# A change to a kernel

A Trainium2 kernel in raw Bass. Each change is traced through the code before it is run; then its result is given, and at the end why.

## The inputs

From the reference program:

~~~python
kernel_name = 'mk_adaln_attn_ffn_d1_seqx_r8_47c608'
~~~

The reference program's inputs, by name, type and shape:

~~~text
x: float32 [64, 32, 512]
itok_Bx16_0_63: int32 [64, 16]
itok_B_207_1644: int32 [64]
itok_B_0_30: int32 [64]
L0_cond_Wq: float32 [4096, 512]
L0_cond_Wk: float32 [1024, 512]
L0_cond_Wv: float32 [1024, 512]
L0_cond_Wo: float32 [512, 4096]
L0_cond_q_norm_w: float32 [128]
L0_cond_k_norm_w: float32 [128]
L0_cond_k_cache: float32 [64, 32, 8, 128]
L0_cond_v_cache: float32 [64, 32, 8, 128]
L0_attn_w_qkv: float32 [6144, 512]
L0_attn_w_dense: float32 [512, 4096]
L0_cond2_weights: float32 [32, 32, 32]
L0_ffn_W_base: float32 [512, 512]
L0_ffn_b_base: float32 [512]
L0_ffn_W_gate: float32 [8, 512]
L0_ffn_A: float32 [8, 16, 512]
L0_ffn_B: float32 [8, 512, 16]
~~~

## The kernel

This version passes the check below. Parts that the changes do not touch are left out, as marked.

~~~python
import math
from contextlib import ExitStack
import numpy as np
import concourse.bass as bass
from concourse import mybir
F32 = mybir.dt.float32
F32R = mybir.dt.float32r
BF16 = mybir.dt.bfloat16
I32 = mybir.dt.int32
ACT = mybir.ActivationFunctionType
ALU = mybir.AluOpType
AX = mybir.AxisListType
B, S, HID = 64, 32, 512
TOK = B * S
P = 128
D, HQ, HK = 128, 32, 8
G = HQ // HK
PAGES, PSIZE, NPP = 64, 32, 16
# ... lines 19 to 21 left out
SEQ = P // S
# ... lines 23 to 25 left out
E, R = 8, 16
# ... lines 27 to 37 left out
def cached_loads(nc, c, scratch):
    k_pool = c["k_pool"][:, :].rearrange("p (a n) -> p a n", a=PAGES)
# ... lines 40 to 44 left out
    def gather_k(pool, b, slot):
        for half in range(2):
# ... lines 47 to 50 left out
            for k in range(NPP // 2):
                m = pool.tensor_copy(k_slots[slot][:, first + k, :], k_pool[:, bass.ds(page[k], 1), :].rearrange("p o n -> p (o n)"))
        m.then_inc(c["k_gathered"], 1)
    c.update(load_q=load_q, load_k_own=load_k_own, gather_k=gather_k)
def stage1(nc, c, a, scratch):
    UN = TILES // 2
    VU = UN
    RU = 2 * UN
    QM = HK * NT * G
    QN = HK * NT
    POOL_PIECES = 8
    with ExitStack() as opened:
        hold = opened.enter_context
        k_pool = c["k_pool"]
        quarter = PAGES // 4 * HK * PSIZE
        x_raw = k_pool[:, 0:quarter].rearrange("p (s k n) -> p s k n", s=2, k=KC)
        rot = k_pool[:, 0:quarter].rearrange("p (z b g s) -> p z b g s", z=2, g=G, s=S)
        rot_rows = k_pool[:, 0:quarter].rearrange("p (z b n) -> p z b n", z=2, n=GS)
        tab_cos = k_pool[:, quarter:quarter + TOK]
        tab_sin = k_pool[:, quarter + TOK:quarter + 2 * TOK]
        sq = k_pool[:, 3 * quarter:4 * quarter].rearrange("p (z g n) -> p z g n", z=2, g=G)
        tab_k = k_pool[:, 2 * quarter:3 * quarter].rearrange("p (t k d) -> p k t d", k=2, d=D)
        early = k_pool[:, 3 * quarter:4 * quarter]
        x_hi = hold(nc.sbuf_tensor("x_hi", [P, KC, TOK], F32R))
        x_lo = hold(nc.sbuf_tensor("x_lo", [P, KC, TOK], F32R))
        early_tiles = c["early_tiles"]
        w_raw, turning, by_cos, by_sin, squares = (early_tiles[k] for k in ("w_raw", "turning", "by_cos", "by_sin", "squares"))
        w_hi = [early_tiles["w_hi0"], hold(nc.sbuf_tensor("w_hi1", [P, KC * 512], F32R))]
        w_lo = [early_tiles["w_lo0"], hold(nc.sbuf_tensor("w_lo1", [P, KC * 512], F32R))]
        turned = hold(nc.sbuf_tensor("turned", [P, 2, 1024], F32))
        sums = hold(nc.sbuf_tensor("sums", [P, HK + 2, TILES * G], F32))
        root = hold(nc.sbuf_tensor("root", [P, 2 * UN, 8], F32))
        nw = hold(nc.sbuf_tensor("nw", [P, 4, 8], F32))
        eps = hold(nc.sbuf_tensor("eps", [P, 1], F32))
        ones = hold(nc.sbuf_tensor("ones", [P, S], F32))
        w_cols = hold(nc.sbuf_tensor("w_cols", [P, 2], F32))
        ps_proj = hold(nc.psum_tensor("ps_proj", [P, 2, 2, 512], F32))
        ps_turn = hold(nc.psum_tensor("ps_turn", [P, 2, 2, 512], F32))
        x_loaded = [hold(nc.semaphore(f"x_loaded{k}")) for k in range(2)]
        x_piece = [hold(nc.semaphore(f"x_piece{t}")) for t in range(NT)]
        w_piece = [hold(nc.semaphore(f"w_piece{q}")) for q in range(KC)]
        x_hi_piece = hold(nc.semaphore("x_hi_piece"))
        x_lo_piece = hold(nc.semaphore("x_lo_piece"))
        w_lo_piece = hold(nc.semaphore("w_lo_piece"))
        x_hi_done = hold(nc.semaphore("x_hi_done"))
        x_lo_done = hold(nc.semaphore("x_lo_done"))
        w_loaded = hold(nc.semaphore("w_loaded"))
        w_hi_done = hold(nc.semaphore("w_hi_done"))
        w_lo_done = hold(nc.semaphore("w_lo_done"))
        proj_done = hold(nc.semaphore("proj_done"))
        proj_free = hold(nc.semaphore("proj_free"))
        squared = hold(nc.semaphore("squared"))
        root_done = hold(nc.semaphore("root_done"))
        dve_step = hold(nc.semaphore("dve_step"))
        halves_done = hold(nc.semaphore("halves_done"))
        rotated = hold(nc.semaphore("rotated"))
        turn_done = hold(nc.semaphore("turn_done"))
        turned_done = hold(nc.semaphore("turned_done"))
        store_free = [hold(nc.semaphore(f"store{k}_free")) for k in range(2)]
        v_copied = hold(nc.semaphore("v_copied"))
        eps_set = hold(nc.semaphore("eps_set"))
        const_loaded = hold(nc.semaphore("const_loaded"))
        pos_ready = hold(nc.semaphore("pos_ready"))
        sines = hold(nc.semaphore("sines"))
        tables_done = hold(nc.semaphore("tables_done"))
        ident_step = hold(nc.semaphore("ident_step"))
        own_set = hold(nc.semaphore("own_set"))
        tab_ready = hold(nc.semaphore("tab_ready"))
        tab_turned = hold(nc.semaphore("tab_turned"))
        tab_copied = hold(nc.semaphore("tab_copied"))
        q_done = hold(nc.semaphore("q_done"))
        q_free = hold(nc.semaphore("q_free"))
        q_squared = hold(nc.semaphore("q_squared"))
        q_sin_done = hold(nc.semaphore("q_sin_done"))
        q_rotated = hold(nc.semaphore("q_rotated"))
        q_sums_done = hold(nc.semaphore("q_sums_done"))
        q_sums_turned = hold(nc.semaphore("q_sums_turned"))
        q_sums_kept = hold(nc.semaphore("q_sums_kept"))
        q_store_free = [hold(nc.semaphore(f"q_store{k}_free")) for k in range(2)]
        q_root_done = hold(nc.semaphore("q_root_done"))
        q_inv_step = hold(nc.semaphore("q_inv_step"))
        q_inv_done = hold(nc.semaphore("q_inv_done"))
        q_scale_done = hold(nc.semaphore("q_scale_done"))
        block = hold(nc.Block())
        angle = turning[:, 0, :].rearrange("p (t f) -> p t f", f=HALF)
        turns = turning[:, 1, :].rearrange("p (t f) -> p t f", f=HALF)
        sin_t = by_cos[:, :].rearrange("p (t f) -> p t f", f=HALF)
        cos_t = by_sin[:, :].rearrange("p (t f) -> p t f", f=HALF)
        key_i = early[:, 0:L].bitcast(I32)
        freq = early[:, 512:512 + HALF]
        half_rows = slice(0, HALF), slice(HALF, D)
        swapped = [turning[:, k // 2, k % 2 * 512:(k % 2 + 1) * 512] for k in range(4)]
        bank = [ps_proj[:, k // 2, k % 2, :] for k in range(4)]
        tab_bank = [ps_turn[:, k // 2, k % 2, :] for k in range(4)]
        sums_rows = turned[:, 0, 0:512]
        wk_row = early[:, 768:896]
        len_i = early[:, 1024:1024 + TILES].bitcast(I32)
# ... lines 148 to 157 stand in the diff
                sp.sem_inc(store_free[k], 16)
                sp.sem_inc(q_store_free[k], 16)
            def load_x(span):
                src = a["xT"][:, span * SPAN:(span + 1) * SPAN].rearrange("(k p) n -> p k n", p=P)
                sp.dma_start(x_raw[:, span % 2, :, :], src).then_inc(x_loaded[span % 2], 16)
            def load_x_piece(t):
                src = a["xT"][:, t * P:(t + 1) * P].rearrange("(k p) n -> p k n", p=P)
                sp.dma_start(x_raw[:, 0, :, t * P:(t + 1) * P], src).then_inc(x_piece[t], 16)
            load_x_piece(0)
            for q in range(KC):
                part = slice(q * 512, (q + 1) * 512)
                sp.dma_start(w_raw[:, part], a["w1"][0][:, part]).then_inc(w_piece[q], 16)
            for t in range(1, NT):
                load_x_piece(t)
            load_x(1)
            sp.dma_start(freq, a["freq"].to_broadcast([P, HALF])).then_inc(const_loaded, 16)
            sp.dma_start(w_cols[:, :], a["qw_cols"]).then_inc(const_loaded, 16)
            sp.dma_start(wk_row, a["kw"].to_broadcast([P, D])).then_inc(const_loaded, 16)
            for s in range(SEQ):
                r = slice(s * S, (s + 1) * S)
                sp.dma_start(len_i[r, :], a["lens_t"][s:s + 1, :].to_broadcast([S, TILES])).then_inc(const_loaded, 16)
                sp.dma_start(c["subj"][r, :], a["subj_t"][s:s + 1, :].to_broadcast([S, TILES])).then_inc(const_loaded, 16)
            sp.dma_start(c["len_all"][:, :], a["lens"].to_broadcast([P, B])).then_inc(const_loaded, 16)
            sp.dma_start(c["table"][0:1, :], a["table"]).then_inc(const_loaded, 16)
            sp.wait_ge(x_lo_piece, NT)
            load_x(2)
            sp.wait_ge(x_lo_done, 1)
            load_x(3)
            def load_pool(part, piece, pieces):
                size = quarter // pieces
                first = part * quarter + piece * size
                cols = slice(first, first + size)
                sp.dma_start(k_pool[:, cols], a["kpool"][:, cols]).then_inc(c["pool_loaded"], 16)
            def next_w(blk):
                if isinstance(blk, int) and blk == 0:
                    sp.wait_ge(w_lo_piece, KC)
                else:
                    sp.wait_ge(w_lo_done, blk)
                sp.dma_start(w_raw[:, :], a["w1"][bass.ds(blk + 1, 1)].rearrange("o p n -> p (o n)")).then_inc(w_loaded, 16)
            def store_v(u, half, done):
                sp.wait_ge(v_copied, done)
                for h in range(2):
                    dst = scratch["v_pages"][u * 2:u * 2 + 2, half * 2 + h, :, :, :].rearrange("t q s n -> (q s) t n")
                    src = turned[:, u % 2, :].rearrange("p (t h n) -> p t h n", t=2, h=2)[:, :, h, :]
                    sp.dma_start(dst, src).then_inc(store_free[u % 2], 16)
            def q_block(i, cb):
                blk = i * 2 + cb
                next_w(blk + 1)
                for span in range(NT):
                    sp.wait_ge(q_rotated, blk * (NT * G) + span * G + G + 2)
# ... lines 208 to 220 stand in the diff
                    src = turned[:, u % 2, :].rearrange("p (b n) -> p b n", n=GS)
                    dst = scratch["kT"][b0:b0 + 2 * SEQ, :, cb, :].rearrange("b p n -> p b n")
                    sp.dma_start(dst, src).then_inc(store_free[u % 2], 16)
# ... lines 224 to 232 stand in the diff
            with sp.Fori(0, 4) as i:
                for cb in range(2):
                    q_block(i, cb)
            for cb in range(2):
                k_block(cb)
            sp.wait_ge(rotated, RU + 1)
            for u in range(UN):
                store_v(u, 1, UN + u + 1)
                if u < 4:
                    for k in range(2):
                        load_pool(2, 2 * u + k, POOL_PIECES)
            for k in range(2):
                sp.wait_ge(store_free[k], 16 + 16 * (VU + RU // 2 + UN))
            sp.wait_ge(const_loaded, 16 * (5 + 2 * SEQ))
        @block.gpsimd
        def _(pool):
            pool.memset(c["ident"][:, :], 0.0).then_inc(ident_step, 1)
            for s in range(SEQ):
                pool.wait_ge(ident_step, s + 1)
                pool.iota(c["tok_i"][s * S:(s + 1) * S, :], pattern=[[0, 1]], base=0, channel_multiplier=1).then_inc(ident_step, 1)
            pool.wait_ge(ident_step, SEQ + 1)
            pool.iota(key_i[:, :], pattern=[[1, L]], base=0, channel_multiplier=0).then_inc(ident_step, 1)
            pool.wait_ge(ident_step, SEQ + 2)
            pool.affine_select(out=c["ident"][:, :], in_=c["ident"][:, :], compare_op=ALU.not_equal, fill=1.0,
                               base=0, pattern=[[-1, P]], channel_multiplier=1).then_inc(ident_step, 1)
            pool.memset(ones[:, :], 1.0).then_inc(ident_step, 1)
            pool.sem_inc(q_sums_kept, 1)
            kept = q_sums.rearrange("p (h b) -> p h b", h=HK)
            with pool.Fori(0, 4) as i:
                for cb in range(2):
                    for span in range(NT):
# ... lines 264 to 275 stand in the diff
                pool.wait_ge(q_store_free[k], 16 + 16 * HK * NT // 2)
# ... lines 277 to 282 stand in the diff
        def _(act):
            act.sem_inc(turned_done, 2)
            act.sem_inc(squared, 1)
            def x_high_piece(t):
                toks = slice(t * P, (t + 1) * P)
                act.wait_ge(x_piece[t], 16)
                act.activation(x_hi[:, :, toks], x_raw[:, 0, :, toks], ACT.Copy).then_inc(x_hi_piece, 1)
            def x_high(span):
                toks = slice(span * SPAN, (span + 1) * SPAN)
                act.wait_ge(x_loaded[span % 2], 16 * ((span + 1) // 2))
                act.activation(x_hi[:, :, toks], x_raw[:, span % 2, :, :], ACT.Copy).then_inc(x_hi_done, 1)
            def split(slot, load, q):
                part = slice(q * 512, (q + 1) * 512)
                if isinstance(load, int) and load == 0:
                    act.wait_ge(w_piece[q], 16)
                elif q == 0:
                    act.wait_ge(w_loaded, load * 16)
                act.activation(w_hi[slot][:, part], w_raw[:, part], ACT.Copy).then_inc(w_hi_done, 1)
            def squares_of(r, blk, u):
                act.wait_ge(proj_done, r + VU + 1)
                act.wait_ge(squared, r + 1)
                for t in range(2):
                    for g in range(G):
                        col = (2 * u + t) * G + g
                        m = act.activation(squares[:, t * G + g, :], ps_proj[:, u % 2, t, g * D:(g + 1) * D], ACT.Square,
                                           accum_out=sums[:, bass.ds(blk, 1), col:col + 1].rearrange("p o n -> p (o n)"))
                m.then_inc(squared, 1)
            def root_of(cb, u):
                r = cb * UN + u
                act.wait_ge(squared, r + 2)
                act.activation(root[:, cb * UN + u, :], sums[:, HK + cb, u * 8:(u + 1) * 8], ACT.Sqrt, bias=eps[:, 0:1], scale=1.0 / D).then_inc(root_done, 1)
            def turn_copy(r, half, u):
                act.wait_ge(turn_done, r + 3)
                act.wait_ge(store_free[u % 2], half * 16 + 16)
                for t in range(2):
                    src = ps_turn[:, u % 2, t, :].rearrange("p (g b s) -> p g b s", g=G, b=SEQ)
                    dst = turned[:, u % 2, t * 512:(t + 1) * 512].rearrange("p (b g s) -> p g b s", g=G, b=SEQ)
                    m = act.activation(dst, src, ACT.Copy)
                m.then_inc(turned_done, 1)
            def v_copy(n, u, stores):
                act.wait_ge(proj_done, n + 1)
                act.wait_ge(store_free[u % 2], stores * 16 + 16)
                for t in range(2):
                    m = act.activation(turned[:, u % 2, t * 512:(t + 1) * 512], ps_proj[:, u % 2, t, :], ACT.Copy)
                m.then_inc(v_copied, 1)
            def tables(part):
                act.wait_ge(tab_turned, part + 1)
                tab = (tab_cos, tab_sin)[part]
                for rows in half_rows:
                    for k in range(4):
                        m = act.activation(tab[rows, k * 512:(k + 1) * 512], tab_bank[k][0:HALF, :], ACT.Copy)
                m.then_inc(tab_copied, 1)
            def q_block(i, cb):
                blk = i * 2 + cb
                for j in range(NT * G):
                    span, g = j // G, j % G
                    m = blk * (NT * G) + j
                    act.wait_ge(q_done, m + 1)
                    act.wait_ge(q_sin_done, m + 1)
                    for to, of in (half_rows, half_rows[::-1]):
                        act.activation(swapped[g][to, :], bank[g][of, :], ACT.Copy)
                    if g == 0:
                        act.wait_ge(q_sums_done, blk * NT + span + 1)
                    act.activation(sq[:, span % 2, g, :], bank[g], ACT.Square).then_inc(q_squared, 1)
                    if j % 2 == 1 and j < 2 * KC:
                        split(cb, blk + 2, j // 2)
            def k_block(cb):
                for u in range(UN):
                    r = cb * UN + u
                    ahead = cb + (u + 2) // UN
                    if not (cb == 1 and u >= UN - 2):
                        squares_of(r + 2, HK + ahead, (u + 2) % UN)
                        root_of(ahead, (u + 2) % UN)
                    if r == 0:
                        act.wait_ge(q_sums_kept, QN + 1)
# ... lines 358 to 366 stand in the diff
            for t in range(1, NT):
                x_high_piece(t)
            x_high(1)
            for u in range(UN):
                if 0 < u < 3:
                    x_high(u + 1)
                if u == 3:
                    act.wait_ge(pos_ready, 1)
                    act.activation(sin_t, angle, ACT.Sin).then_inc(sines, 1)
                    act.activation(cos_t, angle, ACT.Sin, scale=0.5).then_inc(sines, 1)
                v_copy(u, u, u // 2 * 2)
                if 2 <= u < KC + 2:
                    split(1, 1, u - 2)
                if u in (5, 6):
                    tables(u - 5)
            act.wait_ge(eps_set, 1)
            act.wait_ge(tables_done, 1)
            with act.Fori(0, 4) as i:
                for cb in range(2):
# ... lines 386 to 397 stand in the diff
            def step(m):
                steps[0] += 1
                m.then_inc(dve_step, 1)
                dve.wait_ge(dve_step, steps[0])
            def x_low_piece(t):
                toks = slice(t * P, (t + 1) * P)
                dve.wait_ge(x_hi_piece, t + 1)
                dve.tensor_tensor(x_lo[:, :, toks], x_raw[:, 0, :, toks], x_hi[:, :, toks].bitcast(F32), ALU.subtract).then_inc(x_lo_piece, 1)
            def x_low(span):
                toks = slice(span * SPAN, (span + 1) * SPAN)
                dve.wait_ge(x_hi_done, span)
                dve.tensor_tensor(x_lo[:, :, toks], x_raw[:, span % 2, :, :], x_hi[:, :, toks].bitcast(F32), ALU.subtract).then_inc(x_lo_done, 1)
            def split(blk, slot, q):
                part = slice(q * 512, (q + 1) * 512)
                dve.wait_ge(w_hi_done, blk * KC + q + 1)
                m = dve.tensor_tensor(w_lo[slot][:, part], w_raw[:, part], w_hi[slot][:, part].bitcast(F32), ALU.subtract)
                if isinstance(blk, int) and blk == 0:
                    m.then_inc(w_lo_piece, 1)
                elif q == KC - 1:
                    m.then_inc(w_lo_done, 1)
            dve.sem_inc(rotated, 1)
            dve.memset(eps[:, :], EPS).then_inc(eps_set, 1)
            x_low_piece(0)
            for q in range(KC):
                split(0, 0, q)
            for t in range(1, NT):
                x_low_piece(t)
            x_low(1)
            dve.wait_ge(const_loaded, 16 * (5 + 2 * SEQ))
            dve.wait_ge(ident_step, SEQ + 3)
            step(dve.tensor_copy(c["tok_f"][:, :], c["tok_i"][:, :]))
            step(dve.tensor_copy(pos_f, len_i))
            step(dve.tensor_scalar(pos_f, pos_f, c["tok_f"][:, 0:1], None, ALU.add))
            step(dve.tensor_tensor(angle, pos_f.rearrange("p (t o) -> p t o", o=1).to_broadcast([P, TILES, HALF]),
                                   freq.rearrange("p (o f) -> p o f", o=1).to_broadcast([P, TILES, HALF]), ALU.mult))
            magic = 1.5 * 2.0 ** 23
            step(dve.tensor_scalar(turns, angle, 1.0 / (2 * math.pi), magic, ALU.mult, ALU.add))
            step(dve.tensor_scalar(turns, turns, magic, None, ALU.subtract))
            c1 = 6.28125
            c2 = math.floor((2 * math.pi - c1) * 2 ** 22) / 2 ** 22
            c3 = 2 * math.pi - c1 - c2
            for part in (c1, c2, c3):
                step(dve.scalar_tensor_tensor(out=angle, in0=turns, scalar=-part, in1=angle, op0=ALU.mult, op1=ALU.add))
            edge = math.pi * (1 - 1e-7)
            dve.tensor_scalar(angle, angle, edge, -edge, ALU.min, ALU.max).then_inc(pos_ready, 1)
            for span in range(2, NT):
                x_low(span)
            step(dve.tensor_copy(c["key_f"][:, :], key_i[:, :]))
            step(dve.tensor_scalar(c["subj"][:, :], c["subj"][:, :], float(S), c["tok_f"][:, 0:1], ALU.mult, ALU.add))
            step(dve.tensor_copy(c["len_f"][:, :], c["len_all"][:, :]))
            step(dve.tensor_scalar(c["causal"][:, :], c["key_f"][:, 0:S], c["tok_f"][:, 0:1], OUT_OF_REACH, ALU.is_gt, ALU.mult))
            dve.memset(c["own_seq"][:, :], 0.0).then_inc(own_set, 1)
            dve.wait_ge(own_set, 1)
            for s in range(SEQ):
                dve.memset(c["own_seq"][s * S:(s + 1) * S, s:s + 1], 1.0).then_inc(own_set, 1)
            dve.wait_ge(sines, 2)
            step(dve.tensor_tensor(cos_t, cos_t, cos_t, ALU.mult))
            step(dve.tensor_scalar(cos_t, cos_t, -2.0, 1.0, ALU.mult, ALU.add))
            dve.sem_inc(tab_ready, 1)
            for half in range(2):
                cols = slice(half * HALF, (half + 1) * HALF)
                other = slice((1 - half) * HALF, (2 - half) * HALF)
                def w(part):
                    return wk_row[:, part].rearrange("p (o f) -> p o f", o=1).to_broadcast([P, TILES, HALF])
                step(dve.tensor_tensor(tab_k[:, 0, :, cols], cos_t, w(cols), ALU.mult))
                step(dve.tensor_tensor(tab_k[:, 1, :, cols], sin_t, w(other), ALU.mult))
            step(dve.tensor_scalar(tab_k[:, 1, :, 0:HALF], tab_k[:, 1, :, 0:HALF], -1.0, None, ALU.mult))
            step(dve.tensor_scalar(w_cols[0:HALF, 1:2], w_cols[0:HALF, 1:2], -1.0, None, ALU.mult))
            for q in range(KC):
                split(1, 1, q)
            for part, tab in enumerate((tab_cos, tab_sin)):
                dve.wait_ge(tab_copied, part + 1)
                step(dve.tensor_scalar(tab, tab, w_cols[:, part:part + 1], None, ALU.mult))
            dve.sem_inc(tables_done, 1)
            before = steps[0]
            def norm(cb, u):
                k = cb * UN + u
                m = k * 6 + before
# ... lines 476 to 488 left out
            def rotate(r, u, tab, norms):
                tiles = slice(2 * u, 2 * u + 2)
                rows4 = ps_proj[:, u % 2, :, :].rearrange("p t (g d) -> p t g d", d=D)
                cos4 = by_cos[:, :].rearrange("p (t g d) -> p t g d", t=2, d=D)
                sin4 = by_sin[:, :].rearrange("p (t g d) -> p t g d", t=2, d=D)
                dve.wait_ge(squared, r + 2)
                dve.wait_ge(rotated, r + 1)
                dve.tensor_tensor(cos4, rows4, tab[:, 0, tiles, :].rearrange("p t (o d) -> p t o d", o=1).to_broadcast([P, 2, G, D]), ALU.mult)
                for half in range(2):
                    cols = slice(half * HALF, (half + 1) * HALF)
                    other = slice((1 - half) * HALF, (2 - half) * HALF)
                    m = dve.tensor_tensor(sin4[:, :, :, cols], rows4[:, :, :, other],
                                          tab[:, 1, tiles, cols].rearrange("p t (o d) -> p t o d", o=1).to_broadcast([P, 2, G, HALF]), ALU.mult)
                m.then_inc(proj_free, 1)
                if norms:
                    norm(*norms)
                dve.wait_ge(proj_free, r + 1)
                dve.wait_ge(turn_done, r + 1)
                m = dve.tensor_tensor(turning[:, u % 2, :], by_cos[:, :], by_sin[:, :], ALU.add)
                if norms:
                    m.then_inc(halves_done, 1)
                    dve.wait_ge(halves_done, norms[0] * UN + u + 1)
                    m = dve.tensor_tensor(turning[:, u % 2, :].rearrange("p (h d) -> p h d", d=D),
                                          turning[:, u % 2, :].rearrange("p (h d) -> p h d", d=D),
                                          nw[:, 3, :].rearrange("p (h o) -> p h o", o=1).to_broadcast([P, 8, D]), ALU.mult)
                m.then_inc(rotated, 1)
            def q_norm(k):
                if k == 0:
                    dve.wait_ge(q_root_done, 1)
                    dve.tensor_scalar(q_mean, q_sums, 1.0 / D, EPS, ALU.mult, ALU.add).then_inc(q_inv_step, 1)
                elif k == 1:
                    dve.reciprocal(q_inv, q_root).then_inc(q_inv_step, 1)
                elif k == 2:
                    dve.wait_ge(q_inv_step, 2)
                    dve.tensor_tensor(q_step, q_inv, q_inv, ALU.mult).then_inc(q_inv_step, 1)
                elif k == 3:
                    dve.wait_ge(q_inv_step, 3)
                    dve.tensor_tensor(q_step, q_step, q_mean, ALU.mult).then_inc(q_inv_step, 1)
                elif k == 4:
                    dve.wait_ge(q_inv_step, 4)
                    dve.tensor_scalar(q_step, q_step, 0.5 * SCALE, -1.5 * SCALE, ALU.mult, ALU.add).then_inc(q_inv_step, 1)
                elif k == 5:
                    dve.wait_ge(q_inv_step, 5)
                    dve.tensor_tensor(q_inv, q_step, q_inv, ALU.mult).then_inc(q_inv_done, 1)
            dve.sem_inc(q_sin_done, 4)
            dve.sem_inc(q_rotated, 2)
            def turn_sums(n, slot):
                dve.wait_ge(q_sums_done, n + 3)
                dve.wait_ge(q_sums_kept, n + 1)
                dve.transpose(sums_rows, ps_turn[:, slot, 0, :]).then_inc(q_sums_turned, 1)
            def q_block(i, cb, first):
                blk = i * 2 + cb
                for j in range(NT * G):
                    span, g = j // G, j % G
                    m = blk * (NT * G) + j
                    toks = slice(span * SPAN, (span + 1) * SPAN)
                    cols = slice(g % 2 * 512, (g % 2 + 1) * 512)
                    dve.wait_ge(q_squared, m + 1)
                    dve.wait_ge(q_rotated, m + 1)
                    dve.tensor_tensor(by_cos[:, cols], bank[g], tab_cos[:, toks], ALU.mult).then_inc(q_free, 1)
                    dve.tensor_tensor(by_sin[:, cols], swapped[g], tab_sin[:, toks], ALU.mult).then_inc(q_sin_done, 1)
                    if j % 2 == 0 and 2 <= j <= 2 * KC:
                        split(blk + 2, cb, j // 2 - 1)
                    if g == G - 1 and not (first and j == G - 1):
                        turn_sums(blk * NT + span - 1, (span - 1) % 2)
                    dve.wait_ge(q_free, m + 1)
                    dve.wait_ge(q_sin_done, m + 5)
                    if g == 0:
                        dve.wait_ge(q_store_free[span % 2], blk * (16 * NT // 2) + 16 * (span // 2) + 16)
                    dve.tensor_tensor(rot[:, span % 2, :, g, :], by_cos[:, cols].rearrange("p (b s) -> p b s", s=S),
                                      by_sin[:, cols].rearrange("p (b s) -> p b s", s=S), ALU.add).then_inc(q_rotated, 1)
            dve.wait_ge(store_free[0], 16 + 16 * VU)
            for cb in range(2):
                q_block(0, cb, cb == 0)
            with dve.Fori(1, 4) as i:
                for cb in range(2):
                    q_block(i, cb, False)
            turn_sums(QN - 1, (QN - 1) % 2)
            dve.wait_ge(q_rotated, QM + 2)
            for cb in range(2):
                for u in range(UN):
# ... lines 570 to 577 stand in the diff
                early = kind == "v" and n < 2
                if u == 0 and not early:
                    pe.wait_ge(w_lo_done, blk)
                if kind == "v" and n < UN:
                    if n >= 2 and u % 2 == 0:
                        pe.wait_ge(x_lo_done, u // 2)
                    if n >= 2:
                        pe.wait_ge(v_copied, n - 1)
                elif kind == "v" and u >= 2:
                    pe.wait_ge(v_copied, n - 1)
                elif kind == "v":
                    pe.wait_ge(proj_free, RU + u - 1)
                elif n < 2:
                    pe.wait_ge(q_free, QM - 2 + 2 * n)
                else:
                    pe.wait_ge(proj_free, n - 1)
                for t in range(2):
                    cols = slice((2 * u + t) * P, (2 * u + t + 1) * P)
                    if early:
                        pe.wait_ge(x_lo_piece, 2 * u + t + 1)
                    for k in range(KC):
                        w = slice(k * 512, (k + 1) * 512)
                        if early and u == 0 and t == 0:
                            pe.wait_ge(w_lo_piece, k + 1)
                        m = split_product(pe, ps_proj[:, u % 2, t, :], x_hi[:, k, cols], x_lo[:, k, cols],
                                          w_hi[slot][:, w], w_lo[slot][:, w], k == 0, k == KC - 1)
                m.then_inc(proj_done, 1)
            def turn(r, u):
                pe.wait_ge(rotated, r + 2)
                pe.wait_ge(turned_done, r + 1)
                for t in range(2):
                    for g in range(G):
                        j = t * G + g
                        m = pe.transpose(ps_turn[:, u % 2, t, g * P:(g + 1) * P], turning[:, u % 2, j * P:(j + 1) * P], c["ident"][:, :])
                m.then_inc(turn_done, 1)
            def project_q(m):
                blk, span, g = m // (NT * G) + 1, m // G % NT, m % G
                slot = blk % 2
                toks = slice(span * SPAN, (span + 1) * SPAN)
                if m % (NT * G) == 0:
                    pe.wait_ge(w_lo_done, blk)
                if m < G:
                    pe.wait_ge(v_copied, UN - 1 + m // 2)
                else:
                    pe.wait_ge(q_free, m - 3)
                for k in range(KC):
                    w = slice(k * 512 + g * D, k * 512 + (g + 1) * D)
                    p = split_product(pe, bank[g], w_hi[slot][:, w], w_lo[slot][:, w], x_hi[:, k, toks], x_lo[:, k, toks], k == 0, k == KC - 1)
                p.then_inc(q_done, 1)
            def sum_q(n):
                pe.wait_ge(q_squared, n * G + G)
                if n >= 2:
                    pe.wait_ge(q_sums_turned, n - 1)
                for g in range(G):
                    p = pe.matmul(ps_turn[g * S:(g + 1) * S, n % 2, 0, :], ones[:, :], sq[:, n % 2, g, :], start=True, stop=True)
                p.then_inc(q_sums_done, 1)
            def turn_table(part):
                if part == 0:
                    pe.wait_ge(tab_ready, 1)
                else:
                    pe.wait_ge(tab_copied, 1)
                tab = (cos_t, sin_t)[part]
                for t in range(TILES):
                    p = pe.transpose(tab_bank[t // 4][0:HALF, t % 4 * P:(t % 4 + 1) * P], tab[:, t, :], c["ident"][:, :])
                p.then_inc(tab_turned, 1)
            pe.sem_inc(turn_done, 2)
            pe.sem_inc(q_sums_done, 2)
            for n in range(UN):
                project("v", n, 0, 0, n)
                if n == 5:
                    pe.wait_ge(ident_step, SEQ + 4)
                if n in (5, 6):
                    turn_table(n - 5)
            for m in range(QM):
                project_q(m)
                if m % G == 1 and m > G:
                    sum_q(m // G - 1)
            project("k", 0, 9, 1, 0)
            sum_q(QN - 1)
            project("k", 1, 9, 1, 1)
            pe.wait_ge(q_sums_turned, QN)
            for r in range(RU):
                n = r + 2
                if n < RU:
                    project("k", n, 9 + n // UN, (9 + n // UN) % 2, n % UN)
                else:
                    project("v", UN + n - RU, 11, 1, n - RU)
# ... lines 665 to 667 left out
def stage2(nc, hold, c, a, scratch):
    with ExitStack() as opened:
# ... lines 670 to 683 left out
        o_t = place(nc.sbuf_tensor("o_t", [P, 2, SEQ, GS], F32))
# ... lines 685 to 689 left out
        ps_o = place(nc.psum_tensor("ps_o", [P, SEQ, 512], F32))
# ... lines 691 to 728 left out
        def gpsimd(pool):
# ... lines 730 to 735 left out
            def store_o(b, e):
                pool.wait_ge(o_copied, b * 2 + e + 2)
                pool.sem_inc(pool_passed)
                dst = scratch["oT"][bass.ds(b, 1), :, e * SEQ:(e + 1) * SEQ, :]
# ... lines 740 to 744 left out
            def four_of(i, first, last):
                for j in range(SEQ):
                    b = i * SEQ + j
# ... lines 748 to 753 left out
                    if begun and not (last and j == SEQ - 1):
                        pool.wait_ge(pv_done, b * 2)
                        pool.sem_inc(pool_passed)
                        load_v_own(i + (j + 1) // SEQ, (j + 1) % SEQ, (j + 1) % 2)
# ... lines 758 to 767 left out
        def scalar(act, heads):
            act.sem_inc(o_copied, 1)
            def exps(n, k):
# ... lines 771 to 773 left out
                act.activation(probs[:, k % BUF, :], masked[:, k % 2, :], ACT.Exp, bias=shift[:, k % BUF:k % BUF + 1], scale=-1.0,
                               accum_out=total[:, k % BUF:k % BUF + 1]).then_inc(exp_done, 1)
            def normalise(n, k):
                act.wait_ge(inv_done, n + 1)
                act.activation(probs[:, k % BUF, :], probs[:, k % BUF, :], ACT.Copy, scale=inv[:, k % BUF:k % BUF + 1]).then_inc(w_done, 1)
# ... lines 779 to 802 left out
        def vector(dve):
            def reach_of(b, slot):
                dve.tensor_scalar(reach[:, slot, 0:L], c["key_f"][:, :], c["len_f"][:, bass.ds(b, 1)], OUT_OF_REACH,
                                  ALU.is_ge, ALU.mult).then_inc(reach_done, 1)
                dve.tensor_copy(scale_now[:, slot, :], c["q_scale"][:, bass.ds(b, 1), :].rearrange("p o h -> p (o h)")).then_inc(reach_done, 1)
# ... lines 808 to 841 left out
        def tensor(pe):
            def scores(n, k, b):
# ... lines 844 to 850 left out
                for pages, cols in ((slice(0, SPLIT), slice(LOW, 512)), (slice(SPLIT, NPP + 1), slice(512, LOW + KEYS))):
                    for q in range(SEQ):
                        head = e * SEQ + q
# ... lines 854 to 856 left out
            def values(grp, g, loads, pages):
# ... lines 858 to 864 left out
                for t in pages:
                    for q in range(SEQ):
# ... lines 867 to 897 left out
    UN = 2 * NT
# ... lines 899 to 1028 left out
def values_of_y(nc, hold, a, scratch, y, y_hi, y_lo, over3, first_w):
    with ExitStack() as opened:
# ... lines 1031 to 1033 left out
        w_raw = place(nc.sbuf_tensor("yv_w_raw", [P, KC, HK * D], F32))
# ... lines 1035 to 1127 left out
def stage4(nc, hold, c, a, scratch, y_hi, y_lo, w_raw, w_loaded, values):
    with ExitStack() as opened:
# ... lines 1130 to 1145 left out
        ps_o = place(nc.psum_tensor("s4_ps_o", [P, SEQ, 4, GS], F32))
# ... lines 1147 to 1159 left out
        UN = 2 * NT
# ... lines 1161 to 1204 left out
        def scalar(act, heads):
# ... lines 1206 to 1218 left out
            def groups(i, last):
                for k in range(UN):
# ... lines 1221 to 1224 left out
                    act.activation(probs[:, :, :], scores[:, :, :], ACT.Exp, scale=SCALE).then_inc(exp_done, 1)
# ... lines 1226 to 1236 left out
                    for q in range(SEQ):
                        m = act.activation(o_t[:, k % 2, q:BS:SEQ, :], ps_o[:, q, :, :], ACT.Copy)
# ... lines 1239 to 1276 left out
        def tensor(pe, heads):
# ... lines 1278 to 1288 left out
            def score(n, s):
# ... lines 1290 to 1292 left out
                for r in range(4):
                    for q in range(SEQ):
                        b = r * SEQ + q
# ... lines 1296 to 1302 left out
            def groups(i, last):
                for k in range(UN):
# ... lines 1305 to 1314 left out
                    for j in range(4):
                        for q in range(SEQ):
# ... lines 1317 to 1328 left out
def stage6(nc, hold, c, a, x2, mixed, f, out, bank_free, units, ps):
    with ExitStack() as opened:
        place = opened.enter_context
        mix_bd, bias, order_i = f["mix_bd"], f["bias"], f["order_i"]
# ... lines 1333 to 1378 left out
        def vector(dve):
# ... lines 1380 to 1433 left out
            def bias_of(t):
                dve.tensor_tensor(x2[:, t, :], x2[:, t, :], bias[:, :], ALU.add).then_inc(biased, 1)
# ... lines 1436 to 1498 left out
def build(nc, a, out, scratch):
    with ExitStack() as opened:
# ... lines 1501 to 1507 left out
        own_seq = hold(nc.sbuf_tensor("own_seq", [P, SEQ], F32))
        c = dict(ident=ident, tok_i=tok_i, tok_f=tok_f, subj=subj, table=table, causal=causal, own_seq=own_seq)
        with ExitStack() as parts:
            keep = parts.enter_context
            c.update(k_pool=keep(nc.sbuf_tensor("k_pool", [P, PAGES * HK * PSIZE], F32)),
# ... lines 1513 to 1516 left out
                     q_scale=keep(nc.sbuf_tensor("q_scale", [P, B, HK], F32)),
                     qk_loaded=[keep(nc.semaphore(f"qk_loaded{k}")) for k in range(2)],
                     k_gathered=keep(nc.semaphore("k_gathered")))
            with ExitStack() as early:
                first = early.enter_context
                c["early_tiles"] = dict(
                    w_raw=first(nc.sbuf_tensor("w_raw", [P, KC * 512], F32)),
                    w_hi0=first(nc.sbuf_tensor("w_hi0", [P, KC * 512], F32R)), w_lo0=first(nc.sbuf_tensor("w_lo0", [P, KC * 512], F32R)),
                    turning=first(nc.sbuf_tensor("turning", [P, 2, 1024], F32)),
                    by_cos=first(nc.sbuf_tensor("by_cos", [P, 1024], F32)), by_sin=first(nc.sbuf_tensor("by_sin", [P, 1024], F32)),
                    squares=first(nc.sbuf_tensor("squares", [P, 8, D], BF16)))
# ... lines 1528 to 1545 left out
        with ExitStack() as parts:
# ... lines 1547 to 1566 left out
            f = dict(mix_bd=place(nc.sbuf_tensor("s6_mix_bd", [P, TILES, P], F32)),
# ... lines 1568 to 1571 left out
                     bias=place(nc.sbuf_tensor("s6_bias", [P, HID], F32)),
                     order_i=place(nc.sbuf_tensor("s6_order_i", [P, E], I32)))
# ... lines 1574 to 1596 left out
        with nc.sbuf_tensor("s4_w_raw", [P, KC, 5 * D], F32) as w_raw:
            first_w = (w_raw, w_loaded)
        values = values_of_y(nc, hold, a, scratch, y, y_hi, y_lo, over3, first_w)
        hooks.update(loads=values["early_loads"], highs=values["early_highs"], lows=values["early_lows"])
# ... lines 1601 to 1608 left out
        def loads(sp):
# ... lines 1610 to 1612 left out
            sp.dma_start(f["bias"][:, :], a["bias"].to_broadcast([P, HID])).then_inc(f["loaded"], 16)
        def residual_and_mixes(pool):
# ... lines 1615 to 1627 left out
            for s in range(SEQ):
# ... lines 1629 to 1690 left out
def kernel(x, itok_Bx16_0_63, itok_B_207_1644, itok_B_0_30, L0_cond_Wq, L0_cond_Wk, L0_cond_Wv, L0_cond_Wo,
# ... lines 1692 to 1698 left out
    wv = np.asarray(L0_cond_Wv).reshape(2, SEQ, D, HID).transpose(1, 0, 2, 3).reshape(HK * D, HID)
# ... lines 1700 to 1702 left out
    arrays = {
# ... lines 1704 to 1711 left out
        "lens_t": laid(np.asarray(itok_B_207_1644).reshape(TILES, SEQ).T),
        "subj_t": laid(np.asarray(itok_B_0_30).reshape(TILES, SEQ).T),
        "kpool": laid(np.asarray(L0_cond_k_cache).transpose(3, 0, 2, 1)).reshape(D, PAGES * HK * PSIZE),
        "vpool": laid(np.asarray(L0_cond_v_cache).reshape(PAGES, PSIZE, 2, SEQ, D).transpose(0, 3, 1, 2, 4)).reshape(PAGES, P, 2 * D),
# ... lines 1716 to 1724 left out
        "bias": laid(L0_ffn_b_base).reshape(1, HID),
# ... lines 1726 to 1729 left out
    scratch = {
# ... lines 1731 to 1733 left out
        "v_pages": nc.dram_tensor("v_pages_scratch", (TILES, SEQ, SEQ, S, 2 * D), F32).ap(),
# ... lines 1735 to 1740 left out
~~~

## The check

Each version is built for the chip and then run in the instruction-level simulator with its race detector on. The run must end, and the outputs must be finite and agree with the reference within bounds. A version can fail by a data race, a semaphore race, a deadlock, NaN or inf, wrong values, a read of memory that it has not written, or a refusal by the build. The simulator fills memory that was never written with NaN and refuses most reads of bytes that still belong to an earlier tile.

## Change 1, to the kernel above

~~~diff
--- before.py
+++ after.py
@@ -148,10 +148,8 @@
         pos_f = early[:, 1152:1152 + TILES]
         NQ = HK * TILES * G
         q_sums = sums[:, 0:HK, :].rearrange("p h n -> p (h n)")
-        q_root = k_pool[:, quarter:quarter + NQ]
-        q_mean = k_pool[:, quarter + NQ:quarter + 2 * NQ]
-        q_inv = k_pool[:, quarter + 2 * NQ:quarter + 3 * NQ]
-        q_step = k_pool[:, quarter + 3 * NQ:quarter + 4 * NQ]
+        q_root, q_mean = by_cos[:, 0:NQ], by_cos[:, NQ:2 * NQ]
+        q_inv, q_step = by_sin[:, 0:NQ], by_sin[:, NQ:2 * NQ]
         @block.sync
         def _(sp):
             for k in range(2):
@@ -208,13 +206,11 @@
                     dst = scratch["qT"][span * BS:(span + 1) * BS, :, bass.ds(blk, 1), :].rearrange("b p o n -> p b (o n)")
                     sp.dma_start(dst, rot_rows[:, span % 2, :, :]).then_inc(q_store_free[span % 2], 16)
             def k_block(cb):
-                next_w(9 + cb)
                 if cb == 0:
+                    next_w(9)
                     for k in range(2):
                         sp.wait_ge(q_store_free[k], 16 + 16 * HK * NT // 2)
                     sp.wait_ge(q_sums_done, QN + 2)
-                else:
-                    sp.wait_ge(q_scale_done, SEQ * G)
                 for u in range(UN):
                     b0 = u * 2 * SEQ
                     sp.wait_ge(turned_done, cb * UN + u + 3)
@@ -224,9 +220,10 @@
                     if cb == 0:
                         for k in range(2):
                             load_pool(u // 4 * 3, u % 4 * 2 + k, POOL_PIECES)
-                    elif 1 <= u <= 4:
-                        for k in range(2):
-                            load_pool(1, 2 * u - 2 + k, POOL_PIECES)
+                        if u == 5:
+                            next_w(10)
+                    else:
+                        load_pool(1, u, POOL_PIECES)
             next_w(0)
             for u in range(UN):
                 store_v(u, 0, u + 1)
@@ -264,12 +261,6 @@
                         pool.wait_ge(q_sums_turned, (i * 2 + cb) * NT + span + 1)
                         pool.tensor_copy(kept[:, bass.ds(i * 2 + cb, 1), span * BS:(span + 1) * BS].rearrange("p o b -> p (o b)"),
                                          sums_rows.rearrange("p (b s) -> p b s", s=S)[:, :, 0]).then_inc(q_sums_kept, 1)
-            pool.wait_ge(q_inv_done, 1)
-            inv4 = q_inv.rearrange("p (e h b) -> p h e b", e=2, h=SEQ)
-            scale4 = c["q_scale"][:, :, :].rearrange("p b (e g) -> p g e b", g=G)
-            for g in range(G):
-                for q in range(SEQ):
-                    pool.tensor_copy(scale4[q * S:(q + 1) * S, g, :, :], inv4[g * S:(g + 1) * S, q, :, :]).then_inc(q_scale_done, 1)
             pool.wait_ge(turn_done, RU + 2)
             pool.wait_ge(store_free[0], 16 + 16 * (VU + (RU - UN) // 2 + 1))
             for k in range(2):
@@ -277,6 +268,13 @@
             c["load_q"](pool, 0, 0)
             c["load_k_own"](pool, 0, 0)
             c["load_q"](pool, 1, 1)
+            pool.wait_ge(q_inv_done, 1)
+            inv4 = q_inv.rearrange("p (e h b) -> p h e b", e=2, h=SEQ)
+            scale4 = c["q_scale"][:, :, :].rearrange("p b (e g) -> p g e b", g=G)
+            for g in range(G):
+                for q in range(SEQ):
+                    pool.tensor_copy(scale4[q * S:(q + 1) * S, g, :, :], inv4[g * S:(g + 1) * S, q, :, :]).then_inc(q_scale_done, 1)
+            pool.wait_ge(q_scale_done, SEQ * G)
             pool.wait_ge(c["pool_loaded"], 16 * 4 * POOL_PIECES)
             c["gather_k"](pool, 0, 0)
         @block.scalar
@@ -358,9 +356,6 @@
                     turn_copy(r, VU + cb * (UN // 2) + u // 2, u)
                     if u < KC:
                         split(cb, 10 + cb, u)
-                    if r == 0:
-                        act.wait_ge(q_rotated, QM + 2)
-                        act.activation(q_root, q_sums, ACT.Sqrt, bias=eps[:, 0:1], scale=1.0 / D).then_inc(q_root_done, 1)
             x_high_piece(0)
             for q in range(KC):
                 split(0, 0, q)
@@ -386,12 +381,14 @@
                     q_block(i, cb)
             for u in range(2):
                 squares_of(u, HK, u)
-            for u in range(2):
                 root_of(0, u)
             for cb in range(2):
                 k_block(cb)
             for u in range(UN):
                 v_copy(VU + RU + u, u, VU + RU // 2 + u // 2 * 2)
+                if u == 1:
+                    act.wait_ge(rotated, RU + 1)
+                    act.activation(q_root, q_sums, ACT.Sqrt, bias=eps[:, 0:1], scale=1.0 / D).then_inc(q_root_done, 1)
         @block.vector
         def _(dve):
             steps = [0]
@@ -570,8 +567,8 @@
                     rotate(cb * UN + u, u, tab_k, (cb, u))
                     if 1 <= u <= KC:
                         split(10 + cb, cb, u - 1)
-                    if cb == 0 and 2 <= u:
-                        q_norm(u - 2)
+            for k in range(UN - 2):
+                q_norm(k)
         @block.tensor
         def _(pe):
             def project(kind, n, blk, slot, u):
~~~

### Trace

**Step 1. The hunks.**
- Views: `q_root`, `q_mean`, `q_inv` and `q_step` move from the second quarter of `k_pool` to the halves of `by_cos` and `by_sin`.
- sp `k_block`: the wait on `q_scale_done` goes. `next_w(10)` moves to cb 0, u 5. The part 1 loads become one per u at cb 1.
- pool: the copies into `c["q_scale"]` move behind the two `load_q` and the `load_k_own`, with a new wait on `q_scale_done` before the gather.
- act: the Sqrt over `q_sums` leaves `k_block` r 0 together with its wait on `q_rotated`. It goes behind `v_copy` u 1, under `rotated >= RU + 1`. The first two `root_of` calls interleave with `squares_of`.
- dve: the `q_norm` calls run after all rotations.

**Step 2. Sizes.** S = 32, TILES = 16, NT = 4, KC = 4, UN = 8, RU = 16, QM = 128, QN = 32. NQ = 8·16·4 = 512. `by_cos` and `by_sin` are [P, 1024] F32, so `0:NQ` and `NQ:2*NQ` fill them exactly. `inv4` splits 512 as 2·4·64, which fits. All four views are fp32 SBUF, legal for ScalarE, VectorE and GpSimd.

**Step 3. Does the Sqrt overwrite `by_cos` while a rotation needs it?** `rotated` starts at 1 and each rotation adds 1 through its last multiply, so 17 comes after r = 15. That multiply follows `dve.wait_ge(halves_done, ...)`, which follows the add that reads `by_cos` and `by_sin`. At 17 no rotation reads either tile. `q_sums` is complete, because act already passed `q_sums_kept >= QN + 1` at r 0.

**Step 4. Does that wait stall?** act reaches it after `v_copy(25, 1, 16)`, which needs `proj_done` 26. PE issues v u 1 at r 15 after `proj_free >= 16`, so dve is already inside rotation 15. What remains there needs `turn_done >= 16`, which is turn 13 (starting value 2), already past. `squared` and `root_done` come from act instructions earlier on the queue. The body of `norm` is left out, but its roots for u 7 are issued before. `v_copy` needs the k stores, and sp no longer waits on the scale. No cycle shows.

**Step 5. `q_norm`.** `range(UN - 2)` gives k = 0..5.
- k 0 waits for `q_root_done` 1, writes `by_cos[512:1024]` and makes `q_inv_step` 1.
- k 1 writes `by_sin[0:512]` from `q_root` and makes it 2.
- k 2 waits for 2, k 3 for 3, k 4 for 4, k 5 for 5, and k 5 raises `q_inv_done`.

The Trainium skill's VectorE page warns that DRAIN does not make a same-engine read after write safe. Each dependent pair here has its wait. The older reads of both tiles were waited for through `halves_done`.

**Step 6. `next_w(10)` at cb 0, u 5.** `w_lo_done` reaches 10 when dve finishes `split(10, 0, 3)` at u 4. sp gets to u 5 after `turned_done >= 8`, whose rotation 5 follows that split. `w_raw` has then been read by both splits of block 10. act's wait for load 11 is 176 and next_w calls 0..10 give 11·16 = 176. The earlier wait for 160 cannot be filled by the new load, since that load is issued only after block 10 was split.

**Step 7. Part 1 loads.** They overwrite `tab_cos` and `tab_sin`. The last readers are the q products. dve passes `q_rotated >= QM + 2` before rotation 0, and sp at cb 1, u 0 has waited for `turned_done >= 11`, behind rotation 8. The chain closes, and the scale views are no longer in that quarter. Counts: 16 at cb 0, 8 at cb 1 with pieces 0..7, 8 in the tail, 32 in all, equal to `4 * POOL_PIECES`.

**Step 8. The removed `q_rotated` wait on act.** The next writes of act are `squares`, `root`, `sums` rows 8 and 9, `turned` and the weight halves. `sums_rows` in `turned` is covered by `q_sums_kept`. Nothing else leaned on the removed line.

**Step 9. `root_of` interleaved.** `root_of(0, 0)` waits for `squared` 2, raised by the squares just issued. `squares_of(1, HK, 1)` also needs 2 and makes 3. PE's k 1 projection does not depend on the roots. No stall.

**Step 10. The moved pool copies.** Do `load_q` and `load_k_own` write over `by_cos` or `by_sin`? pool waits for `turn_done >= RU + 2`, which says that the turning tiles are dead, but it does not cover the Sqrt, which may still be pending. The early tiles sit in their own ExitStack: 8 + 8 + 8 + 8 + 4 + 4 + 2 = 42 KiB. `k_pool` 64, x 64, early 42, `w_hi1`/`w_lo1` 16 and `turned` 8 already make 194 KiB of about 208, so slots of about 17 KiB each must share old bytes, most plausibly these. `by_cos` would be at 32 to 36 KiB of that region and `by_sin` at 36 to 40.

Two slots of 17 pages take 34 KiB and two q slots 8 KiB. With q first, `load_q` writes 0 to 8 and slot 0 of k is 8 to 25, clear of both tiles, and only slot 1 of k covers them. With k first, the q slots take 34 to 42 and the loads collide with `q_mean` and `q_inv`. The allocation lines (1528 to 1545) are left out, so this stays open.

**Step 11. After the copies.** `pool.wait_ge(q_scale_done, SEQ * G)` waits for 16, and the loops give 4·4 = 16. It orders the reads of `q_inv` before `gather_k` and whatever follows, so a later fill of slot 1 is safe. `c["q_scale"]` is complete before stage 2. Most of the copies cross from one 32-partition group to another, as two-operand copies with one input each. Their producer is VectorE, waited for through `q_inv_done`.

**Step 12. Weighing.** Every printed chain closes. The riskiest new access is the Sqrt write into `by_cos`, closed by `act.wait_ge(rotated, RU + 1)`. What is left is the possible overlap of the q slots with the two tiles, a data race if the hidden allocation puts k first. The forecast is a pass with that reservation.

Verdict before the run: it passes the check (chance of passing: 62 in 100).

### Result

The version passed the check. It also gave the right result on a Trainium2 chip.

## Why change 1 passed

A near version failed with a data race:

~~~text
RaceCondition: Serialization hazard (Pool instruction with Q7 core 0 reading SBUF partitions 32-47 then Pool instruction with Q7 core 2 reading SBUF partitions 32-47): the earlier instruction is Pool instruction #56 and engine Pool is only synchronized with Pool instructions through #45 when the current instruction issues; two Q7 cores both reading, or both writing, the same 16 SBUF partitions at the same time can corrupt data and hang the Pool engine (seen on trn2 hardware). Make the Pool engine wait for the earlier instruction's completion before it issues the current one.
Earlier instruction:
[cut]
~~~

From that version to this one:

~~~diff
--- before.py
+++ after.py
@@ -275,4 +275,5 @@
                 for q in range(SEQ):
                     pool.tensor_copy(scale4[q * S:(q + 1) * S, g, :, :], inv4[g * S:(g + 1) * S, q, :, :]).then_inc(q_scale_done, 1)
+            pool.wait_ge(q_scale_done, SEQ * G)
             pool.wait_ge(c["pool_loaded"], 16 * 4 * POOL_PIECES)
             c["gather_k"](pool, 0, 0)
~~~

The weak place is on the Pool queue, where the scale copies now run directly ahead of `gather_k`. A copy from `inv4[g * S:(g + 1) * S, q, :, :]` with g = 1 starts at partition 32, so its core 0 reads partitions 32-47. The gather's `tensor_copy` reads `k_pool[:, ...]` from partition 0, so its core 2 reads the same 16 partitions. The message gives the rule: two Q7 cores must not read the same 16 partitions at once, and issue order does not prevent it.

`pool.wait_ge(q_scale_done, SEQ * G)` keeps it right. The 4·4 copies each add 1, so the value 16 means that all have completed. The near version lacks only this line, and its run reports core 0 then core 2 on 32-47, with Pool synchronized only through #45 and the earlier instruction #56. That the pair is a g = 1 copy and the gather is likely, since the message's instruction text is cut. The wait on `pool_loaded` counts DMAs that no longer wait for the copies, so it does not order them.

Before the change, the old position was covered indirectly. sp waited for `q_scale_done` at cb 1, after `next_w(10)` but before that half's stores and its part 1 loads, and Pool's wait on `pool_loaded` for all 32 loads then came after the copies. This change removes that sp wait. Among the 16 copies, every operand spans 32 partitions, so only cores 0 and 1 work, each on its own half.

The trace in hindsight. The forecast was right. Recounted and correct: 512 columns, `rotated` 17, `proj_done` 26, `w_loaded` 176, 32 pool loads, 42 and 194 KiB, 16 copies.

Step 11 came closest: it counts the wait and says that it orders the `q_inv` reads before `gather_k`, but gives a later slot fill as the reason and never compares the Q7 cores of the two kinds of copy. Step 7 deals with the part 1 loads that the removed sp wait on `q_scale_done` had held back, but no step follows the order that this wait had also given between the copies and `gather_k`.

Step 10 rests on left-out allocation lines and a guessed order of slots. The pass settles that doubt: no load races with `by_cos` or `by_sin`. Step 4 leans in part on the left-out body of `norm`.

To carry over. When a wait on their semaphore is removed elsewhere, trace which later Pool instruction it had ordered.
